# A change to a kernel

A Trainium2 kernel in raw Bass. Each change is traced through the code before it is run; then its result is given, and at the end why.

## The inputs

From the reference program:

~~~python
kernel_name = 'mk_lm_tower_d1_tok_ids768_r4_3e7bb3'
~~~

The reference program's inputs, by name, type and shape:

~~~text
x: int32 [64, 128]
fside_BSS_adj_cooc: float32 [64, 128, 128]
itok_BS_1_30519: int32 [64, 128]
fside_BSS_adj_het: float32 [64, 128, 128]
itok_BS_0_30521: int32 [64, 128]
fside_BSS_adj_isg: float32 [64, 128, 128]
itok_BS_1_30520: int32 [64, 128]
L0_tok_word_emb: float32 [30522, 192]
L0_tok_pos_emb: float32 [128, 192]
L0_tok_W_cooc: float32 [16, 192]
L0_tok_b_cooc: float32 [16]
L0_tok_W_het: float32 [16, 192]
L0_tok_b_het: float32 [16]
L0_tok_W_isg: float32 [16, 192]
L0_tok_b_isg: float32 [16]
L0_tok_W_proj: float32 [192, 240]
L0_tok_b_proj: float32 [192]
L0_tok_ln_gamma: float32 [192]
L0_tok_ln_beta: float32 [192]
L0_attn_w1: float32 [16, 3]
L0_attn_b1: float32 [16]
L0_attn_w2: float32 [16, 16]
L0_attn_b2: float32 [16]
L0_attn_w3: float32 [192, 16]
L0_attn_b3: float32 [192]
L0_attn_freq: float32 [16]
L0_attn_deltas_abs: float32 [192]
L0_attn_bias: float32 [192]
L0_ffn_Wr: float32 [8, 192]
L0_ffn_Wi: float32 [8, 768, 192]
L0_ffn_bi: float32 [8, 768]
L0_ffn_Wo: float32 [8, 192, 768]
L0_ffn_bo: float32 [8, 192]
~~~

## The kernel

This version passes the check below. Parts that the changes do not touch are left out, as marked.

~~~python
from contextlib import ExitStack
import concourse.bass as bass
from concourse import mybir
B, S, D = 64, 128, 192
V = 30522
GRAPHS, GD = 3, 16
E, F = 8, 768
D0 = 128
D1 = D - D0
PG = D1 + GRAPHS * GD
Q = 4
NQ = B // Q
FC = F // 128
WI, WO = 2 * F, FC * D
WE = WI + WO
UP, DOWN = WI + FC, WO + D
BLOB = UP + DOWN
XROW = 2 * D + 4
TS = 256
NT = (2 * B * S + E * (TS - 1)) // TS
NC = NT * TS // 128
CC = 8
NCH = D // CC
RING = 4
KG = GRAPHS * Q
QG = 4
GRP = QG * Q
NG = NQ // QG
XR = D // D1
HC = D // 2
PIECES = ((0, 8), (8, 24), (32, 32))
GROUPS = ((0, 32), (32, 32))
HALF = B // 2
W3 = 3
WB = 2
ROUNDS = -(-NT // WB)
AHEAD = 3
RX = 4
TG = 16
TB = B // TG
PICKS = 2 * TB
ID_0 = float((127 + 7 - B) * S)
NFFT = 2 * S
EPS_TOK, EPS_LN = 1e-12, 1e-5
TWO_PI = 6.283185307179586
C1 = 6.28125
C2 = 0.0019350051879882812
C3 = TWO_PI - C1 - C2
MAGIC = 12582912.0
SPARE = TS
def tower(nc, t, out):
    fp32, bf16, i32, u32 = mybir.dt.float32, mybir.dt.bfloat16, mybir.dt.int32, mybir.dt.uint32
    ALU, ACT, AX = mybir.AluOpType, mybir.ActivationFunctionType, mybir.AxisListType
    ctx = ExitStack()
    with ctx:
        def sb(name, shape, dt=fp32):
            return ctx.enter_context(nc.sbuf_tensor(name, shape, dt))
        def sem(name):
            return ctx.enter_context(nc.semaphore(name))
        def repeat(ap, at, n):
            dims = [list(d) for d in ap.ap]
            dims.insert(at, [0, n])
            return bass.AP(tensor=ap.tensor, offset=ap.offset, ap=dims)
        def reverse(ap):
            dims = [list(d) for d in ap.ap]
            step, n = dims[-1]
            dims[-1] = [-step, n]
            return bass.AP(tensor=ap.tensor, offset=ap.offset + step * (n - 1), ap=dims)
        def after(eng, semaphore, value):
            if not isinstance(value, int) or value > 0:
                eng.wait_ge(semaphore, value)
        def steps(eng, n, body, first=1, last=0):
            for it in range(first):
                body(it)
            with eng.Fori(first, n - last) as it:
                body(it)
            for it in range(n - last, n):
                body(it)
        out_rows = out[0:B * S, :].rearrange("(b s) d -> b s d", s=S)
        kpad_d = nc.dram_tensor("kpad_d", (D, NFFT), fp32).ap()
        xtab_d = nc.dram_tensor("xtab_d", (B * S, XROW // 2), fp32).ap()
        blob_d = nc.dram_tensor("blob_d", (E, 128, BLOB), fp32).ap()
        def parts(room):
            up_w, down_w = room[:, 0:UP], room[:, UP:BLOB]
            return (up_w[:, 0:WI // 2].bitcast(bf16), up_w[:, WI // 2:WI].bitcast(bf16), up_w[:, WI:UP],
                    down_w[:, 0:WO // 2].bitcast(bf16), down_w[:, WO // 2:WO].bitcast(bf16), down_w[:, WO:DOWN])
        ident = sb("ident", [128, 128])
        identb = sb("identb", [128, 128], bf16)
        tri = sb("tri", [128, 128], bf16)
        ones_b = sb("ones_b", [128, 128], bf16)
        zero_f = sb("zero_f", [128, 2, D])
        iota_f = sb("iota_f", [128, 256])
        iota_r = sb("iota_r", [128, NC, 2], bf16)
        cst = sb("cst", [128, 128 + 128 + 256 + 128 + 1 + NC + 2 * TG])
        powers = cst[:, 641 + NC:641 + NC + 2 * TG].rearrange("p (k g) -> p k g", k=2)
        mean_w = sb("mean_w", [128, Q])
        cs = sb("cs", [128, 2, KG])
        ids_i = sb("ids_i", [128, 1 + GRAPHS, B], i32)
        wp0 = sb("wp0", [128, D])
        wp1 = sb("wp1", [PG, D])
# ... lines 101 to 134 left out
        U = U_room[:, 0:D * B]
# ... lines 136 to 152 left out
        def carve(n):
            at[0] += n
            assert at[0] <= 2 * GRAPHS * Q * D
            return rt[:, at[0] - n:at[0]]
        oh = carve(2 * E * B).rearrange("p (k b e) -> p k b e", k=2, e=E)
        sl = carve(E * B).rearrange("p (b e) -> p b e", e=E)
        ohb = sb("ohb", [128, E * B], bf16)
        cum = sb("cum", [128, E * B], bf16)
        def of_group(room, g):
            first, n = GROUPS[g]
            return room[:, E * first:E * (first + n)].rearrange("p (e b) -> p e b", e=E)
        cnt = carve(4 * E).rearrange("p (a e) -> p a e", a=4)
        slot = carve(2 * B)
        sloti = carve(3 * 2 * B).bitcast(i32).rearrange("p (a k b) -> p a k b", a=3, k=2)
        slq = sb("slq", [128, TG, 2, TB], bf16)
        slp = sb("slp", [128, TG, 2, TB], bf16)
        cnti = sb("cnti", [128, 2, E], i32)
        row_k = sb("row_k", [128, NC])
        row_o = carve(NC)
        id_f = carve(NC)
        id_g = sb("id_g", [128, NC], i32)
        id_s = sb("id_s", [128, NC], i32)
        eidr = carve(1)
        eid = sb("eid", [1, NT], i32)
        tp = old_adj[:, 0:2 * CC * 128].rearrange("p (a c t) -> p a c t", a=2, c=CC)
        seg = wst[:, 1600:1600 + E * HALF].rearrange("p (e b) -> p e b", e=E)
        hot_p = wst[:, 0:1024].bitcast(bf16).rearrange("p (a m n i) -> p a m n i", a=2, m=PICKS // 2, i=2)
        hot_q = old_adj[:, 0:NC * PICKS].bitcast(bf16).rearrange("p (a m n i) -> p a m n i", a=2, m=PICKS // 2, i=2)
        hot_s = old_adj[:, NC * PICKS:2 * NC * PICKS].bitcast(bf16).rearrange("p (a m n i) -> p a m n i", a=2, m=PICKS // 2, i=2)
        def sums(i):
            return bank[5 + i // 2][:, (i % 2) * NC:(i % 2 + 1) * NC]
        wbuf = [U_room[:, w * BLOB:(w + 1) * BLOB] for w in range(WB)]
        flat = Hs[:, :, :].rearrange("p b d -> p (b d)")
        at_h = [0]
        def carve_h(n):
            at_h[0] += n
            assert at_h[0] <= D * B
            return flat[:, at_h[0] - n:at_h[0]]
        hf = [carve_h(FC * TS).rearrange("p (f n) -> p f n", f=FC) for _ in range(W3)]
        hh = [carve_h(FC * TS // 2).bitcast(bf16).rearrange("p (f n) -> p f n", f=FC) for _ in range(W3)]
        hl = [carve_h(FC * TS // 2).bitcast(bf16).rearrange("p (f n) -> p f n", f=FC) for _ in range(W3)]
        yo = carve_h(RX * 2 * D).rearrange("p (a h d) -> p a h d", a=RX, h=2)
        xg_f = blob[:, 0:RX * XROW].rearrange("p (a h x) -> p a h x", a=RX, h=2)
        xs = wst[:, 0:2 * 2 * D].bitcast(bf16).rearrange("p (a h x) -> p a h x", a=2, h=2)
        xgT = blob[:, RX * XROW:RX * XROW + W3 * 3 * TS // 2].bitcast(bf16).rearrange("p (a c n) -> p a c n", a=W3, c=3)
        wk = sb("wk", [128, W3, 2])
        bank = [ctx.enter_context(nc.psum_tensor(f"bank{i}", [128, 512], fp32)) for i in range(8)]
# ... lines 200 to 214 left out
        pool_turn = sem("pool_turn")
# ... lines 216 to 240 left out
        xrow_out = sem("xrow_out")
        h_out = sem("h_out")
        xn_t = sem("xn_t")
        var_ready = sem("var_ready")
# ... lines 245 to 262 left out
        table = sem("table")
        ids_done = sem("ids_done")
        wi_in = [sem(f"wi_in{w}") for w in range(WB)]
        wo_in = [sem(f"wo_in{w}") for w in range(WB)]
        xg_in = [sem(f"xg_in{x}") for x in range(RX)]
        x_hi = sem("x_hi")
        x_lo = sem("x_lo")
        xg_t = sem("xg_t")
        xgT_ready = sem("xgT_ready")
        up = sem("up")
        gelu = sem("gelu")
        hid = sem("hid")
        down = sem("down")
        biased = sem("biased")
        yo_ready = sem("yo_ready")
        scat = [sem(f"scat{h}") for h in range(2)]
        block = ctx.enter_context(nc.Block())
        N_LOADS = 17
        def store_expert(eng, e):
            eng.wait_ge(w_lo, e + 1)
            eng.dma_start(blob_d[bass.ds(e, 1), :, :].rearrange("e p x -> p (e x)"), blob[:, :]).then_inc(w_out, 16)
        @block.sync
        def _(sp):
            n = [0]
            def load(dst, src):
                n[0] += 1
                sp.dma_start(dst, src).then_inc(loaded, 16)
            sp.dma_start(ids_i[:, :, :], t["ids"].rearrange("p (j b) -> p j b", j=1 + GRAPHS)).then_inc(ids_in, 16)
            load(cst[:, :], t["cst"])
            load(wp0[:, :], t["WpT"][0:D0, :])
            load(wp1[:, :], t["WpT"][D0:D0 + PG, :])
            load(pos[:, :], t["pos"])
            load(bproj[:, :], t["b_proj"].partition_broadcast(128))
            load(scale_shift[:, :], t["gamma_beta"].partition_broadcast(128))
# ... lines 297 to 309 left out
            load(net[0:3, 19 + D:35 + D + S], t["net_in"])
            assert n[0] == N_LOADS, n[0]
            def load_adj(i, p):
                for j in range(GRAPHS):
                    sp.dma_start(adj_s[:, p, j, :, :].rearrange("p r h -> p (r h)"),
                                 t["adj"][j][bass.ds(i * Q, Q), :, :].rearrange("b (c r) h -> (b c) (r h)", r=Q)).then_inc(adj_in[p], 16)
            def load_expert(e):
                sp.dma_start(wst[:, :], t["wsrc"][bass.ds(e, 1), :, :].rearrange("e p x -> p (e x)")).then_inc(w_in, 16)
                bi, bo = parts(blob)[2], parts(blob)[5]
                sp.dma_start(bi, t["bi"][bass.ds(e, 1), :, :].rearrange("e p x -> p (e x)")).then_inc(w_in, 16)
                sp.dma_start(bo,
                              t["bo"][bass.ds(e, 1), :, :].rearrange("e o x -> o (e x)").to_broadcast([128, D])).then_inc(w_in, 16)
# ... lines 322 to 324 left out
            with sp.Fori(0, NQ // 2 - 1) as it:
# ... lines 326 to 328 left out
                sp.wait_ge(w_out, 16 * (it + 1))
                sp.sem_inc(sp_turn, 1)
                load_expert(it + 1)
            sp.wait_ge(kready, 2)
# ... lines 333 to 335 left out
            def load_toep(c, s):
                src = bass.AP(tensor=kpad_d.tensor, offset=c * (CC * NFFT), ap=[[1, 128], [NFFT, CC], [1, 128]])
                sp.dma_start(toep[:, s, :, :], src).then_inc(toep_in[s], 16)
# ... lines 339 to 342 left out
            with sp.Fori(1, NCH // RING) as it:
                for s in range(RING):
                    sp.wait_ge(turned, it * RING + s + 1 - RING)
                    load_toep(it * RING + s, s)
            def store_rows(g):
                sp.dma_start(out_rows[bass.ds(g * GRP, GRP), :, :].rearrange("b s d -> s b d"),
                             Hs[:, bass.ds(g * GRP, GRP), :]).then_inc(h_out, 16)
            def store_inputs(g):
                sp.wait_ge(wts_done, g // 2 + 1)
                sp.sem_inc(sp_turn, 1)
                sp.wait_ge(ln_done, QG * (g + 1))
                sp.sem_inc(sp_turn, 1)
                sp.dma_start(xtab_d[bass.ds(g * (GRP * S), GRP * S), :].rearrange("(b s) x -> s b x", s=S),
                             xrow_f[:, bass.ds(g * GRP, GRP), :]).then_inc(xrow_out, 16)
            sp.wait_ge(cast_done, 1)
            sp.dma_start(out[B * S:B * S + SPARE, :].rearrange("(a p) d -> p a d", a=2),
                         zero_f[:, :, :]).then_inc(h_out, 16)
            sp.wait_ge(conv_read, NCH)
            for g in range(NG):
                store_rows(g)
            for g in range(NG):
                store_inputs(g)
            sp.wait_ge(w_out, 16 * E)
            sp.wait_ge(xrow_out, 16 * NG)
            sp.wait_ge(eid_done, 1)
            def expert(q):
                return sp.value_load(eid[0:1, bass.ds(q, 1)], min_val=0, max_val=E - 1)
            def load_up(e, w):
                sp.dma_start(wbuf[w][:, 0:UP], blob_d[bass.ds(e, 1), :, 0:UP].rearrange("e p x -> p (e x)")).then_inc(wi_in[w], 16)
            def load_down(e, w):
                sp.dma_start(wbuf[w][:, UP:BLOB], blob_d[bass.ds(e, 1), :, UP:BLOB].rearrange("e p x -> p (e x)")).then_inc(wo_in[w], 16)
            for w in range(WB):
                load_up(expert(w), w)
                load_down(expert(w), w)
            def reload_up(q, w):
                e, held = expert(q), expert(q - WB)
                sp.wait_ge(gelu, FC // 2 * (q - WB + 1))
                sp.sem_inc(sp_turn, 1)
                with sp.If(e != held):
                    load_up(e, w)
                with sp.Else():
                    sp.sem_inc(wi_in[w], 16)
            def reload_down(q, w):
                e, held = expert(q), expert(q - WB)
                sp.wait_ge(biased, q - WB + 1)
                sp.sem_inc(sp_turn, 1)
                with sp.If(e != held):
                    load_down(e, w)
                with sp.Else():
                    sp.sem_inc(wo_in[w], 16)
            def reload(it):
                for w in range(WB):
                    q = WB * it + w
                    if isinstance(q, int) and q >= NT:
                        break
                    reload_up(q, w)
                    if not (isinstance(q, int) and q == WB):
                        reload_down(q - 1, 1 - w)
            reload(1)
            with sp.Fori(2, ROUNDS - 1) as it:
                reload(it)
            reload(ROUNDS - 1)
            reload_down(NT - 1, (NT - 1) % WB)
            sp.wait_ge(h_out, 16 * (NG + 1))
            for h in range(2):
                sp.wait_ge(scat[h], 16 * NT)
        @block.gpsimd
        def _(pool):
            def gathers(i):
                p = i % 2
                if i > 0:
                    pool.wait_ge(ev_in[1 - p][1], 16 * Q * ((i - 1) // 2 + 1))
                after(pool, emb_t, i - 1)
                for b in range(Q):
                    pool.indirect_dma_start(emb_g[:, p, b, :], None, t["word_emb"],
                                            bass.IndirectOffsetOnAxis(ap=ids_i[:, 0, i * Q + b:i * Q + b + 1], axis=0)).then_inc(emb_in[p], 16)
                after(pool, gvec, i - 1)
                for j in range(GRAPHS):
                    landed = emb_in[p] if j < 2 else ev_in[p][0]
                    if j > 0:
                        pool.wait_ge(landed, 16 * Q * (i // 2 + 1))
                    for b in range(Q):
                        pool.indirect_dma_start(ev_g[:, p, j, b, :], None, t["word_emb"],
                                                bass.IndirectOffsetOnAxis(ap=ids_i[:, 1 + j, i * Q + b:i * Q + b + 1], axis=0)).then_inc(ev_in[p][j], 16)
            pool.wait_ge(ids_in, 16)
            for i in range(NQ):
                gathers(i)
            for c in range(D0 // CC, NCH):
                k = c * CC - D0
                pool.wait_ge(conv_read, c + 1)
                nc.gpsimd.tensor_copy(rest_h[:, :, k:k + CC], Hs[:, :, c * CC:(c + 1) * CC]).then_inc(rest_done, 1)
            def fetch(q):
                after(pool, hid, q - RX + 1)
                for h in range(2):
                    pool.indirect_dma_start(xg_f[:, q % RX, h, :], None, xtab_d,
                                            bass.IndirectOffsetOnAxis(ap=id_g[:, 2 * q + h:2 * q + h + 1], axis=0)).then_inc(xg_in[q % RX], 16)
            def add_rows(q):
                for h in range(2):
                    after(pool, scat[h], 16 * q)
                pool.wait_ge(yo_ready, q + 1)
                for h in range(2):
                    pool.indirect_dma_start(out, bass.IndirectOffsetOnAxis(ap=id_s[:, 2 * q + h:2 * q + h + 1], axis=0), yo[:, q % RX, h, :], None,
                                            compute_op=ALU.add).then_inc(scat[h], 16)
            pool.wait_ge(xrow_out, 16 * NG)
            pool.wait_ge(w_out, 16 * E)
            pool.wait_ge(ids_done, 1)
            for q in range(AHEAD):
                fetch(q)
            pool.wait_ge(h_out, 16 * (NG + 1))
            for q in range(NT):
                if q + AHEAD < NT:
                    fetch(q + AHEAD)
                if q >= 2:
                    add_rows(q - 2)
            for q in range(NT - 2, NT):
                add_rows(q)
        @block.tensor
        def _(pe):
            mm = nc.tensor.matmul
            pe.wait_ge(loaded, 16 * N_LOADS)
            mm(bank[7][0:16, 0:128], w1T, net_z, start=True, stop=True).then_inc(filt_step, 1)
            nc.tensor.transpose(bank[1][:, 0:128], pos[:, 0:D0], cst[:, 0:128])
            nc.tensor.transpose(bank[1][0:D1, 128:256], pos[:, D0:D], cst[:, 0:128]).then_inc(pos_t, 1)
            pe.wait_ge(pos_ts, 1)
            mm(bank[2][:, 0:D], posT0[:, :], wp0[:, :], start=True, stop=False)
# ... lines 468 to 473 left out
            def filter_layer(n):
                pe.wait_ge(filt_in, n)
                if n == 1:
                    mm(bank[7][0:16, 128:256], w2T, sinb[:, 3, :], start=True, stop=True).then_inc(filt_step, 1)
                else:
                    mm(bank[7][:, 256:384], w3T[:, 0:D0], sinb[:, 4, :], start=True, stop=True)
                    mm(bank[7][0:D1, 384:512], w3T[:, D0:D], sinb[:, 4, :], start=True, stop=True).then_inc(filt_step, 1)
                    pe.wait_ge(kready, 2)
            def column_means(i, p):
                pe.wait_ge(summed, i + 1)
                after(pe, cs_ready, i)
                for j in range(GRAPHS):
                    k = p * KG + j * Q
                    last = mm(bank[0][:, k:k + Q], adj_s[:, p, j, 0, :], mean_w[:, :], start=True, stop=True)
                last.then_inc(colsum, 1)
            def turn_embeddings(it, i, p):
                after(pe, xt_ready, i)
                pe.wait_ge(emb_in[p], 16 * Q * (it + 1))
                for b in range(Q):
                    nc.tensor.transpose(bank[1][:, b * 128:(b + 1) * 128], emb_g[:, p, b, 0:D0], ident[:, :])
                    last = nc.tensor.transpose(bank[2][0:D1, b * 128:(b + 1) * 128], emb_g[:, p, b, D0:D], ident[:, :])
                last.then_inc(emb_t, 1)
            def graph_vectors(it, i, p):
                pe.wait_ge(cs_ready, i + 1)
                after(pe, gfeat_ready, i)
                for j in range(GRAPHS):
                    pe.wait_ge(ev_in[p][j], 16 * Q * (it + 1))
                    for b in range(Q):
                        k = j * Q + b
                        mm(bank[3][:, k:k + 1], ev_g[:, p, j, b, 0:D0], cs[:, p, k:k + 1], start=True, stop=True)
                        last = mm(bank[3][:, 16 + k:17 + k], ev_g[:, p, j, b, D - 128:D], cs[:, p, k:k + 1], start=True, stop=True)
                last.then_inc(gvec, 1)
            def graph_features(i):
                pe.wait_ge(gt_ready, i + 1)
                for j in range(GRAPHS):
                    for c in range(2):
                        last = mm(bank[3][:, 256:256 + Q], wg[:, c, j, :], gt_s[:, c, j * Q:(j + 1) * Q],
                                  start=j == 0 and c == 0, stop=j == GRAPHS - 1 and c == 1)
                last.then_inc(gfeat, 1)
            def project(i, p):
                after(pe, proj_read, i - 1)
                pe.wait_ge(gfeat_ready, i + 1)
                for b in range(Q):
                    ps = bank[4 + 2 * p + b // 2][:, (b % 2) * D:(b % 2 + 1) * D]
                    mm(ps, xt0[:, p, b * 128:(b + 1) * 128], wp0[:, :], start=True, stop=False)
                    last = mm(ps, xt1[0:PG, p, b * 128:(b + 1) * 128], wp1[:, :], start=False, stop=True)
                last.then_inc(proj, 1)
# ... lines 521 to 537 left out
            def chunk(it, s):
                c = it * RING + s
                pe.wait_ge(turned, c + 1)
                for k in range(CC):
                    n = 2 if k < CC - 1 else 1
                    last = mm(bank[6 + s % 2][:, k * B:(k + n) * B], tp[:, s % 2, k, :],
                              Ut[:, bass.ds(c * CC + k, n), :].rearrange("p c b -> p (c b)"), start=True, stop=True)
                last.then_inc(conv, 1)
# ... lines 546 to 566 left out
            def score(i):
                p = i % 2
                g = next(k for k, (first, n) in enumerate(GROUPS) if i * Q < first + n)
                pe.wait_ge(xnT_ready, i + 1)
                after(pe, chosen, g - 1)
                for h in range(Q // 2):
                    at_h = (i * Q - GROUPS[g][0] + 2 * h) * E
                    for r in range(XR):
                        last = mm(bank[3 + g % 2][:, at_h:at_h + 128], xnT[:, p, XR * h + r, :], wr[:, r, :], start=r == 0, stop=r == XR - 1)
                last.then_inc(logits, 1)
            def rank(g):
                pe.wait_ge(hot_ready, g + 1)
                first, n = GROUPS[g]
                place = bank[7][:, E * first:E * (first + n)]
                by_row = lambda ap: ap.rearrange("p e b -> p b e")
                mm(place, tri[:, :], by_row(of_group(ohb, g)), start=True, stop=False)
                last = mm(place, ones_b[:, :], by_row(of_group(cum, g)), start=False, stop=g == 0)
                for k in range(g):
                    ends = of_group(cum, k)[:, :, GROUPS[k][1] - 1]
                    last = mm(place, ones_b[:, :], repeat(ends, 1, n), start=False, stop=k == g - 1)
                last = mm(bank[0][:, 0:E], ones_b[:, :], of_group(cum, g)[:, :, n - 1], start=g == 0, stop=g == len(GROUPS) - 1)
                last.then_inc(ranks, 1)
# ... lines 589 to 613 left out
            def turn_rows(q):
                pe.wait_ge(x_lo, q + 1)
                for h in range(2):
                    for c in range(3):
                        last = nc.tensor.transpose(xT_ps[:, c * TS + h * 128:c * TS + h * 128 + 128],
                                                   xs[:, q % 2, h, c * 128:(c + 1) * 128], identb[:, :])
                last.then_inc(xg_t, 1)
# ... lines 621 to 663 left out
        def _(act):
# ... lines 665 to 668 left out
            def filter_sine(n):
                act.wait_ge(filt_arg, n + 1)
                f(sinb[:, 3 + n, :], sinb[:, 2, :], ACT.Sin).then_inc(filt_in, 1)
            def filter_decay():
                trow = cst[:, 512:640]
                f(dec[:, 0, :], trow, ACT.Exp, scale=filt[:, 0, 3:4])
                f(dec[0:D1, 1, :], trow[0:D1, :], ACT.Exp, scale=filt[0:D1, 1, 3:4]).then_inc(dec_done, 1)
# ... lines 676 to 678 left out
            def column_copy(i, p):
                act.wait_ge(colsum, i + 1)
                after(act, gvec, i - 1)
                f(cs[:, p, :], bank[0][:, p * KG:(p + 1) * KG], ACT.Copy).then_inc(cs_ready, 1)
            def embedding_copy(i, p):
                act.wait_ge(emb_t, i + 1)
                after(act, proj, i - 1)
                f(xt0[:, p, :], bank[1][:, :], ACT.Copy)
                f(xt1[0:D1, p, :], bank[2][0:D1, :], ACT.Copy).then_inc(xt_ready, 1)
            def graphs(i, p):
                act.wait_ge(gvec, i + 1)
                f(gt_s[:, 0, :], bank[3][:, 0:KG], ACT.Copy)
                f(gt_s[:, 1, :], bank[3][:, 16:16 + KG], ACT.Copy).then_inc(gt_ready, 1)
                act.wait_ge(gfeat, i + 1)
                f(xt1[D1:PG, p, :].rearrange("p (b s) -> p b s", b=Q), repeat(bank[3][D1:PG, 256:256 + Q], 2, 128), ACT.Relu,
                  bias=gbias[D1:PG, :]).then_inc(gfeat_ready, 1)
            def normal(i, p):
                act.wait_ge(ln_ready, i + 1)
                for b in range(Q):
                    last = f(Ut[:, :, bass.ds(i * Q + b, 1)].rearrange("p c b -> p (c b)"),
                             Hs[:, bass.ds(i * Q + b, 1), :].rearrange("p b d -> p (b d)"), ACT.Identity,
                             scale=ln2[:, p, 0, b:b + 1], bias=ln2[:, p, 1, b:b + 1])
                last.then_inc(rows_done, 1)
            def split_hi(e):
                act.wait_ge(w_in, 48 * (e + 1))
                f(parts(blob)[0], wst[:, 0:WI], ACT.Copy)
                f(parts(blob)[3], wst[:, WI:WE], ACT.Copy).then_inc(w_hi, 1)
# ... lines 706 to 723 left out
            def turn(it, s):
                act.wait_ge(toep_in[s], 16 * (it + 1))
                after(act, conv, it * RING + s - 1)
                f(tp[:, s % 2, :, :], reverse(toep[:, s, :, :]), ACT.Copy).then_inc(turned, 1)
# ... lines 728 to 735 left out
            def seeds(k):
                first, n = PIECES[k]
                b = slice(first, first + n)
                act.wait_ge(var_ready, k + 1)
                f(seed[:, 1, b], seed[:, 0, b], ACT.Sqrt, scale=-2.0).then_inc(seed_ready, 1)
            def turned_for(b):
                return max(0, min(NQ, -(-((b + 1) * XROW // 2 - 72 * B) // (Q * D1))))
            def row_part(b):
                if b % Q == 0:
                    act.wait_ge(moments_done, next(k for k, (first, n) in enumerate(PIECES) if b < first + n) + 1)
                last = f(xrow_f[:, b, 0:D], Hs[:, b, :], ACT.Identity, scale=ln3[:, 0, b:b + 1], bias=ln3[:, 1, b:b + 1])
                if b % Q == Q - 1:
                    last.then_inc(ln_done, 1)
            def turned_parts(i):
                p = i % 2
                src = (bank[1], bank[2]) if p == 0 else (bank[5], bank[6])
                act.wait_ge(xn_t, i + 1)
                after(act, logits, i - 1)
                f(xnT[:, p, 0:4, :], src[0][:, :].rearrange("p (c n) -> p c n", c=4), ACT.Copy)
                f(xnT[:, p, 4:6, :], src[1][:, 0:256].rearrange("p (c n) -> p c n", c=2), ACT.Copy).then_inc(xnT_ready, 1)
            def gap_exp(h):
                act.wait_ge(gap_ready, h + 1)
                b = slice(h * HALF, (h + 1) * HALF)
                f(wsm[:, 1, b], wsm[:, 0, b], ACT.Exp).then_inc(exp_done, 1)
# ... lines 760 to 783 left out
            def row_hi(q):
                act.wait_ge(xg_in[q % RX], 32 * (q // RX + 1))
                after(act, xg_t, q - 1)
                f(xs[:, q % 2, :, 0:D], xg_f[:, q % RX, :, 0:D], ACT.Copy).then_inc(x_hi, 1)
            row_hi(0)
            act.wait_ge(h_out, 16 * (NG + 1))
            def hidden(q, w):
                bi = parts(wbuf[q % WB])[2]
                for c in range(0, FC, 2):
                    act.wait_ge(up, FC // 2 * q + c // 2 + 1)
                    for d in (c, c + 1):
                        ps = bank[2 + c // 2][:, (d % 2) * TS:(d % 2 + 1) * TS]
                        f(hh[w][:, d, :], ps, ACT.Gelu, bias=bi[:, d:d + 1])
                        last = f(hf[w][:, d, :], ps, ACT.Gelu, bias=bi[:, d:d + 1])
                    last.then_inc(gelu, 1)
# ... lines 799 to 804 left out
        def _(dve):
# ... lines 806 to 832 left out
            v.tensor_scalar(filt[:, 0, 3:4], filt[:, 0, 0:1], -1.0, None, ALU.mult)
            v.tensor_scalar(filt[0:D1, 1, 3:4], filt[0:D1, 1, 0:1], -1.0, None, ALU.mult).then_inc(cast_done, 1)
            def filter_argument(n):
                dve.wait_ge(filt_step, n + 1)
# ... lines 837 to 851 left out
            def filter_taps():
                dve.wait_ge(filt_step, 3)
                dve.wait_ge(dec_done, 1)
                for c, n in ((0, D0), (1, D1)):
                    kk = kT[0:n, c, 0:S]
                    v.tensor_scalar(kk, bank[7][0:n, 256 + 128 * c:384 + 128 * c], filt[0:n, c, 1:2], 1.0 / NFFT, ALU.add, ALU.mult)
                    fence()
                    v.tensor_tensor(kk, kk, dec[0:n, c, :], ALU.mult)
                    fence()
                    v.tensor_tensor(kT[0:n, c, S - 1:S], kT[0:n, c, S - 1:S], filt[0:n, c, 2:3], ALU.add).then_inc(kready, 1)
# ... lines 862 to 886 left out
            def aggregate(n):
                fence()
                for b in range(n):
                    v.bn_aggr(mv[:, b, :], stats[:, b, :])
                fence()
            def moments(n, src):
                for b in range(n):
                    v.bn_stats(stats[:, b, :], src(b))
                aggregate(n)
# ... lines 896 to 916 left out
            def split_lo(e):
                dve.wait_ge(w_hi, e + 1)
                hi_up, lo_up, _, hi_down, lo_down, _ = parts(blob)
                v.tensor_tensor(lo_up, wst[:, 0:WI], hi_up, ALU.subtract)
                v.tensor_tensor(lo_down, wst[:, WI:WE], hi_down, ALU.subtract).then_inc(w_lo, 1)
            def row_sums(i, p, turn):
                dve.wait_ge(adj_in[p], 16 * GRAPHS * turn)
                a = adj_s[:, p, :, :, :]
                v.tensor_tensor(a[:, :, 0:2, :], a[:, :, 0:2, :], a[:, :, 2:4, :], ALU.add)
                fence()
                v.tensor_tensor(a[:, :, 0, :], a[:, :, 0, :], a[:, :, 1, :], ALU.add).then_inc(summed, 1)
# ... lines 928 to 930 left out
            def pairs(it):
                if not (isinstance(it, int) and it == NQ // 2 - 1):
                    row_sums(2 * it + 2, 0, it + 2)
                rows(2 * it, 0)
                if isinstance(it, int) and it == 0:
                    filter_argument(1)
                    filter_taps()
                if not (isinstance(it, int) and it > 0):
                    split_lo(it)
                if not (isinstance(it, int) and it == NQ // 2 - 1):
                    row_sums(2 * it + 3, 1, it + 2)
                rows(2 * it + 1, 1)
# ... lines 943 to 948 left out
            def add_conv(it, s):
                c = it * RING + s
                dve.wait_ge(conv, c + 1)
                h = Hs[:, :, bass.ds(c * CC, CC)]
                v.tensor_tensor(h, h, bank[6 + s % 2][:, :].rearrange("p (c b) -> p b c", b=B), ALU.add).then_inc(conv_read, 1)
            fence()
            def block_stats(r, places):
                for b in places:
                    v.bn_stats(hstats[:, b, r, :], Hs[:, b:b + 1, r * D1:(r + 1) * D1].rearrange("p b d -> p (b d)"))
# ... lines 958 to 970 left out
            def variances(k):
                first, n = PIECES[k]
                block_stats(2, range(first, first + n))
                fence()
                for b in range(first, first + n):
                    v.bn_aggr(hmv[:, b, :], hstats[:, b, :, :])
                fence()
                b = slice(first, first + n)
                v.tensor_scalar(seed[:, 0, b], hmv[:, b, 1], EPS_LN, -0.5, ALU.add, ALU.mult).then_inc(var_ready, 1)
# ... lines 980 to 993 left out
            def choices(g):
# ... lines 995 to 1000 left out
                for k in range(2):
                    v.tensor_reduce(best[:, k, 0:n], src, AX.X, ALU.max)
                    fence()
                    v.tensor_tensor(pick[:, 0, 0:n, :], src, repeat(best[:, k, 0:n], 2, E), ALU.is_equal)
                    fence()
                    v.tensor_tensor(pick[:, 0, 0:n, :], pick[:, 0, 0:n, :], rev, ALU.mult)
                    fence()
                    v.tensor_reduce(best[:, 2 + k, 0:n], pick[:, 0, 0:n, :], AX.X, ALU.max)
                    fence()
                    v.tensor_tensor(oh[:, k, b, :], rev, repeat(best[:, 2 + k, 0:n], 2, E), ALU.is_equal)
                    fence()
                    if k == 0:
# ... lines 1013 to 1016 left out
            def hot_sum(g):
                first, n = GROUPS[g]
                b = slice(first, first + n)
                flat_e = lambda ap: ap.rearrange("p e b -> p (e b)")
                v.tensor_tensor(of_group(ohb, g).rearrange("p e b -> p b e"), oh[:, 0, b, :], oh[:, 1, b, :], ALU.add)
                fence()
                v.tensor_tensor_scan(flat_e(of_group(cum, g)), flat_e(seg), flat_e(of_group(ohb, g)), 0.0,
                                     ALU.mult, ALU.add).then_inc(hot_ready, 1)
            def gaps(h):
                b = slice(h * HALF, (h + 1) * HALF)
                v.tensor_tensor(wsm[:, 0, b], wsm[:, 0, b], ln3[:, 0, b], ALU.mult).then_inc(gap_ready, 1)
            def shares(h):
                b = slice(h * HALF, (h + 1) * HALF)
                dve.wait_ge(exp_done, h + 1)
                v.tensor_scalar(wsm[:, 2, b], wsm[:, 1, b], 1.0, None, ALU.add)
                fence()
                v.reciprocal(wsm[:, 3, b], wsm[:, 2, b])
                fence()
                v.tensor_copy(xrow_f[:, b, D], wsm[:, 3, b])
                v.scalar_tensor_tensor(xrow_f[:, b, D + 1], wsm[:, 1, b], 1.0, wsm[:, 3, b], ALU.subtract, ALU.mult).then_inc(wts_done, 1)
# ... lines 1037 to 1050 left out
            dve.wait_ge(ranks, len(GROUPS))
            v.tensor_scalar(cnti[:, 0, :], bank[0][:, 0:E], float(TS - 1), None, ALU.add)
            fence()
            v.tensor_scalar(cnti[:, 1, :], cnti[:, 0, :], 8, None, ALU.logical_shift_right)
            fence()
            v.tensor_copy(cnt[:, 1, :], cnti[:, 1, :])
# ... lines 1057 to 1059 left out
            v.tensor_tensor(cnt[:, 3, :], cnt[:, 2, :], cnt[:, 1, :], ALU.subtract)
            v.tensor_scalar(cnt[:, 0, :], cnt[:, 2, :], cst[:, 640:641], None, ALU.is_le)
            fence()
            v.tensor_reduce(eidr, cnt[:, 0, :], AX.X, ALU.add).then_inc(experts_at, 1)
            v.scalar_tensor_tensor(sl, repeat(cnt[:, 3, :], 1, B), float(TS), bank[7][:, :].rearrange("p (b e) -> p b e", e=E), ALU.mult, ALU.add)
            fence()
            v.tensor_tensor(oh, oh, repeat(sl, 1, 2), ALU.mult)
            fence()
            v.tensor_reduce(slot, oh.rearrange("p k b e -> p (k b) e"), AX.X, ALU.add)
            fence()
            v.tensor_copy(sloti[:, 0, :, :].rearrange("p k b -> p (k b)"), slot)
            fence()
            v.tensor_scalar(sloti[:, 1, :, :], sloti[:, 0, :, :], 7, None, ALU.logical_shift_right)
            v.tensor_scalar(sloti[:, 2, :, :], sloti[:, 0, :, :], 127, None, ALU.bitwise_and)
            fence()
            for a, places in ((1, slq), (2, slp)):
                v.tensor_copy(places[:, :, :, :], sloti[:, a, :, :].rearrange("p k (t g) -> p g k t", g=TG))
            fence()
            def one_hot(out, places, g, width):
                here = places[:, g, :, :].rearrange("p k (m i) -> p (k m) i", i=2)
                return v.tensor_tensor(out, repeat(iota_r[:, 0:width, :], 1, PICKS // 2), repeat(here, 2, width), ALU.is_equal)
            for g in range(TG):
                after(dve, hot_s_ready, g - 1)
                one_hot(hot_q[:, g % 2, :, :, :], slq, g, NC).then_inc(hot_q_ready, 1)
                after(dve, pick_used, g - 1)
                one_hot(hot_p[:, g % 2, :, :, :], slp, g, 128).then_inc(hot_p_ready, 1)
                if g == 1:
                    dve.wait_ge(eid_turned, 1)
                    v.tensor_scalar(eid[:, :], bank[1][0:1, 0:NT], float(E - 1), None, ALU.min).then_inc(eid_done, 1)
            dve.wait_ge(table, 1)
            v.tensor_scalar(id_f, sums(0), 2.0 ** -B, None, ALU.mult)
            for i in range(1, TB):
                fence()
                v.scalar_tensor_tensor(id_f, sums(i), 2.0 ** (TG * i - B), id_f, ALU.mult, ALU.add)
            fence()
            v.tensor_scalar(id_s[:, :], id_f.bitcast(i32), 16, None, ALU.logical_shift_right)
            fence()
            v.tensor_copy(id_f, id_s[:, :])
            fence()
            v.tensor_scalar(row_o, id_f, 0.5, None, ALU.is_lt)
            v.tensor_scalar(row_k[:, :], id_f, ID_0 + B * S - 0.5, None, ALU.is_gt)
            fence()
            v.tensor_scalar(id_f, id_f, ID_0, 0.0, ALU.subtract, ALU.max)
            v.tensor_tensor(row_o, row_o, cst[:, 641:641 + NC], ALU.mult)
            fence()
            v.scalar_tensor_tensor(id_f, row_k[:, :], -float(B * S), id_f, ALU.mult, ALU.add)
            fence()
            v.tensor_copy(id_g[:, :], id_f)
            v.tensor_tensor(id_s[:, :], id_f, row_o, ALU.add)
            fence()
            dve.sem_inc(ids_done, 1)
            def row_lo(q):
                dve.wait_ge(x_hi, q + 1)
                rows, split = xg_f[:, q % RX, :, :], xs[:, q % 2, :, :]
                v.tensor_tensor(split[:, :, D:D + D1], rows[:, :, D0:D], split[:, :, D0:D], ALU.subtract)
                v.tensor_tensor(split[:, :, D + D1:2 * D], rows[:, :, 0:D0], split[:, :, 0:D0], ALU.subtract).then_inc(x_lo, 1)
            def transposed(q, w):
                dve.wait_ge(xg_t, q + 1)
                v.tensor_copy(xgT[:, w, :, :], bank[0][:, :].bitcast(bf16)[:, 0:3 * TS].rearrange("p (c n) -> p c n", c=3)).then_inc(xgT_ready, 1)
            def weights(q, w):
                for h in range(2):
                    v.scalar_tensor_tensor(wk[:, w, h:h + 1], xg_f[:, q % RX, h, D + 1:D + 2], row_k[:, 2 * q + h:2 * q + h + 1],
                                           xg_f[:, q % RX, h, D:D + 1], ALU.mult, ALU.add)
            def split_hidden(q, w, blocks):
                for c in blocks:
                    dve.wait_ge(gelu, FC // 2 * q + c // 2 + 1)
                    last = v.tensor_tensor(hl[w][:, c:c + 2, :], hf[w][:, c:c + 2, :], hh[w][:, c:c + 2, :], ALU.subtract)
                return last
            def bias_out(q):
                w, x = q % W3, q % RX
                for h in range(2):
                    after(dve, scat[h], 16 * (q - RX + 1))
                dve.wait_ge(down, q + 1)
                v.tensor_tensor(yo[:, x, :, :], bank[5 + w][:, 0:2 * D].rearrange("p (h d) -> p h d", h=2),
                                repeat(parts(wbuf[q % WB])[5], 1, 2), ALU.add).then_inc(biased, 1)
                fence()
                for h in range(2):
                    last = v.tensor_scalar(yo[:, x, h, :], yo[:, x, h, :], wk[:, w, h:h + 1], None, ALU.mult)
                last.then_inc(yo_ready, 1)
            row_lo(0)
            transposed(0, 0)
            dve.wait_ge(h_out, 16 * (NG + 1))
            for q in range(NT):
                weights(q, q % W3)
                if q + 1 < NT:
                    row_lo(q + 1)
                after(dve, down, q - W3 + 1)
                if q == 0:
                    transposed(1, 1)
                split_hidden(q, q % W3, (0, 2))
                if 0 < q < NT - 1:
                    transposed(q + 1, (q + 1) % W3)
                split_hidden(q, q % W3, (4,)).then_inc(hid, 1)
                if q > 0:
                    bias_out(q - 1)
            bias_out(NT - 1)
def kernel(**inputs):
    import numpy as np
    import concourse.bacc as bacc
    from concourse.bass_utils import run_bass_kernel_spmd
    a = {k: np.asarray(x) for k, x in inputs.items()}
    L = "L0_tok_"
    t = np.linspace(0.0, 1.0, S).astype(np.float32)
    w = 2.0 * np.pi * np.linspace(0.0, float(S - 1), S) / S
    zT = np.stack([t, np.cos(1e-4 * w), -np.sin(1e-4 * w)]).astype(np.float32)[:, ::-1]
    r = np.arange(128, dtype=np.float32)
    cst = np.concatenate([np.eye(128, dtype=np.float32), (r[:, None] < r[None, :]).astype(np.float32),
                          np.tile(np.arange(256, dtype=np.float32), (128, 1)), np.tile(t[::-1], (128, 1)), r[:, None],
                          (B * S + r[:, None] + 128 * (np.arange(NC) % 2)[None, :]).astype(np.float32),
                          np.ldexp(np.float32(128) + r[:, None], np.concatenate([np.arange(TG) + B * k for k in range(2)])[None, :])
                          .astype(np.float32)], axis=1)
    Wi, Wo = a["L0_ffn_Wi"], a["L0_ffn_Wo"]
    wiT = Wi.transpose(0, 2, 1)
    rest = wiT[:, D0:, :]
    wsrc = np.concatenate([wiT[:, :D0, :], np.concatenate([rest, rest], axis=1),
                           Wo.transpose(0, 2, 1).reshape(E, FC, 128, D).transpose(0, 2, 1, 3).reshape(E, 128, FC * D)], axis=2)
    ids = np.stack([a["x"], a["itok_BS_1_30519"], a["itok_BS_0_30521"], a["itok_BS_1_30520"]])
    col = lambda x: x[:, None]
    arrays = {
        "ids": ids.transpose(2, 0, 1).reshape(S, -1),
        "cst": cst,
        "adj0": a["fside_BSS_adj_cooc"], "adj1": a["fside_BSS_adj_het"], "adj2": a["fside_BSS_adj_isg"],
        "word_emb": a[L + "word_emb"], "pos": a[L + "pos_emb"], "WpT": a[L + "W_proj"].T,
        "b_proj": a[L + "b_proj"], "gamma_beta": np.concatenate([a[L + "ln_gamma"], a[L + "ln_beta"]]),
        "WgT": np.concatenate([a[L + "W_cooc"].T, a[L + "W_het"].T, a[L + "W_isg"].T], axis=1),
        "gbias": col(np.concatenate([a[L + "b_cooc"], a[L + "b_het"], a[L + "b_isg"]])),
        "WrT": a["L0_ffn_Wr"].T,
        "filt": np.stack([a["L0_attn_deltas_abs"], a["L0_attn_b3"], a["L0_attn_bias"]], axis=1),
        "net": np.concatenate([a["L0_attn_w2"].T, a["L0_attn_w3"].T,
                               np.stack([a["L0_attn_b1"], a["L0_attn_b2"], a["L0_attn_freq"]], axis=1)], axis=1),
        "net_in": np.concatenate([a["L0_attn_w1"].T, zT], axis=1),
        "wsrc": wsrc, "bi": a["L0_ffn_bi"].reshape(E, FC, 128).transpose(0, 2, 1), "bo": a["L0_ffn_bo"][:, None, :],
    }
    nc = bacc.Bacc("TRN2", target_bir_lowering=False, num_devices=1)
    feeds, handles = {}, {}
    for name, x in arrays.items():
        feeds[f"in_{name}"] = np.ascontiguousarray(x)
        handles[name] = nc.dram_tensor(f"in_{name}", x.shape, mybir.dt.from_np(x.dtype), kind="ExternalInput").ap()
    handles["adj"] = [handles[f"adj{j}"] for j in range(GRAPHS)]
    out = nc.dram_tensor("out_0", (B * S + SPARE, D), mybir.dt.float32, kind="ExternalOutput").ap()
    tower(nc, handles, out)
    res = run_bass_kernel_spmd(nc, [feeds], core_ids=[0])
    return res.results[0]["out_0"][0:B * S].reshape(B, S, D)
~~~

## The check

Each version is built for the chip and then run in the instruction-level simulator with its race detector on. The run must end, and the outputs must be finite and agree with the reference within bounds. A version can fail by a data race, a semaphore race, a deadlock, NaN or inf, wrong values, a read of memory that it has not written, or a refusal by the build. The simulator fills memory that was never written with NaN and refuses most reads of bytes that still belong to an earlier tile.

## Change 1, to the kernel above

~~~diff
--- before.py
+++ after.py
@@ -47,7 +47,8 @@
 C2 = 0.0019350051879882812
 C3 = TWO_PI - C1 - C2
 MAGIC = 12582912.0
-SPARE = TS
+SPARE = 2 * TS
+LATE = 8
 def tower(nc, t, out):
     fp32, bf16, i32, u32 = mybir.dt.float32, mybir.dt.bfloat16, mybir.dt.int32, mybir.dt.uint32
     ALU, ACT, AX = mybir.AluOpType, mybir.ActivationFunctionType, mybir.AxisListType
@@ -174,6 +175,8 @@
         id_s = sb("id_s", [128, NC], i32)
         eidr = carve(1)
         eid = sb("eid", [1, NT], i32)
+        marks = sb("marks", [1, 3, LATE])
+        late = sb("late", [1, LATE], i32)
         tp = old_adj[:, 0:2 * CC * 128].rearrange("p (a c t) -> p a c t", a=2, c=CC)
         seg = wst[:, 1600:1600 + E * HALF].rearrange("p (e b) -> p e b", e=E)
         hot_p = wst[:, 0:1024].bitcast(bf16).rearrange("p (a m n i) -> p a m n i", a=2, m=PICKS // 2, i=2)
@@ -275,9 +278,11 @@
         down = sem("down")
         biased = sem("biased")
         yo_ready = sem("yo_ready")
-        scat = [sem(f"scat{h}") for h in range(2)]
+        scat = [[sem(f"scat{h}{a}") for a in range(2)] for h in range(2)]
         block = ctx.enter_context(nc.Block())
         N_LOADS = 17
+        def landed_by(q):
+            return 16 * (q // 2 + 1)
         def store_expert(eng, e):
             eng.wait_ge(w_lo, e + 1)
             eng.dma_start(blob_d[bass.ds(e, 1), :, :].rearrange("e p x -> p (e x)"), blob[:, :]).then_inc(w_out, 16)
@@ -355,8 +360,8 @@
                 sp.dma_start(xtab_d[bass.ds(g * (GRP * S), GRP * S), :].rearrange("(b s) x -> s b x", s=S),
                              xrow_f[:, bass.ds(g * GRP, GRP), :]).then_inc(xrow_out, 16)
             sp.wait_ge(cast_done, 1)
-            sp.dma_start(out[B * S:B * S + SPARE, :].rearrange("(a p) d -> p a d", a=2),
-                         zero_f[:, :, :]).then_inc(h_out, 16)
+            sp.dma_start(out[B * S:B * S + SPARE, :].rearrange("(a p) d -> p a d", p=128),
+                         repeat(zero_f[:, 0, :], 1, SPARE // 128)).then_inc(h_out, 16)
             sp.wait_ge(conv_read, NCH)
             for g in range(NG):
                 store_rows(g)
@@ -405,7 +410,8 @@
             reload_down(NT - 1, (NT - 1) % WB)
             sp.wait_ge(h_out, 16 * (NG + 1))
             for h in range(2):
-                sp.wait_ge(scat[h], 16 * NT)
+                for a in range(2):
+                    sp.wait_ge(scat[h][a], landed_by(NT - 2 + a))
         @block.gpsimd
         def _(pool):
             def gathers(i):
@@ -437,17 +443,23 @@
                     pool.indirect_dma_start(xg_f[:, q % RX, h, :], None, xtab_d,
                                             bass.IndirectOffsetOnAxis(ap=id_g[:, 2 * q + h:2 * q + h + 1], axis=0)).then_inc(xg_in[q % RX], 16)
             def add_rows(q):
+                before = held[q] if q in held else landed_by(q - 1)
                 for h in range(2):
-                    after(pool, scat[h], 16 * q)
+                    if q > 1:
+                        pool.wait_ge(scat[h][q % 2], landed_by(q - 2))
+                    if q > 0:
+                        pool.wait_ge(scat[h][(q - 1) % 2], before)
+                        pool.sem_inc(pool_turn, 1)
                 pool.wait_ge(yo_ready, q + 1)
                 for h in range(2):
                     pool.indirect_dma_start(out, bass.IndirectOffsetOnAxis(ap=id_s[:, 2 * q + h:2 * q + h + 1], axis=0), yo[:, q % RX, h, :], None,
-                                            compute_op=ALU.add).then_inc(scat[h], 16)
+                                            compute_op=ALU.add).then_inc(scat[h][q % 2], 16)
             pool.wait_ge(xrow_out, 16 * NG)
             pool.wait_ge(w_out, 16 * E)
             pool.wait_ge(ids_done, 1)
             for q in range(AHEAD):
                 fetch(q)
+            held = {NT - LATE + k: pool.value_load(late[0:1, k:k + 1], min_val=landed_by(NT - LATE - 3), max_val=landed_by(NT - 2)) for k in range(LATE)}
             pool.wait_ge(h_out, 16 * (NG + 1))
             for q in range(NT):
                 if q + AHEAD < NT:
@@ -1086,6 +1098,18 @@
                 if g == 1:
                     dve.wait_ge(eid_turned, 1)
                     v.tensor_scalar(eid[:, :], bank[1][0:1, 0:NT], float(E - 1), None, ALU.min).then_inc(eid_done, 1)
+            raw = bank[1][0:1, :]
+            assert (NT - LATE) % 2 == 1
+            v.tensor_copy(marks[:, 0, :], raw[:, NT - LATE:NT])
+            fence()
+            v.tensor_tensor(marks[:, 1, :], raw[:, NT - LATE - 1:NT - 1], marks[:, 0, :], ALU.not_equal)
+            fence()
+            v.scalar_tensor_tensor(marks[:, 2, :], marks[:, 0, :], E - 0.5, marks[:, 1, :], ALU.is_lt, ALU.mult)
+            fence()
+            v.tensor_tensor(marks[:, 1, :].rearrange("o (k i) -> o k i", i=2), marks[:, 2, :].rearrange("o (k i) -> o k i", i=2),
+                            repeat(cst[0:1, 256:256 + LATE // 2], 2, 2), ALU.add)
+            fence()
+            v.tensor_scalar(late[:, :], marks[:, 1, :], 16.0, float(landed_by(NT - LATE - 3)), ALU.mult, ALU.add)
             dve.wait_ge(table, 1)
             v.tensor_scalar(id_f, sums(0), 2.0 ** -B, None, ALU.mult)
             for i in range(1, TB):
@@ -1128,7 +1152,8 @@
             def bias_out(q):
                 w, x = q % W3, q % RX
                 for h in range(2):
-                    after(dve, scat[h], 16 * (q - RX + 1))
+                    if q >= RX:
+                        dve.wait_ge(scat[h][q % 2], landed_by(q - RX))
                 dve.wait_ge(down, q + 1)
                 v.tensor_tensor(yo[:, x, :, :], bank[5 + w][:, 0:2 * D].rearrange("p (h d) -> p h d", h=2),
                                 repeat(parts(wbuf[q % WB])[5], 1, 2), ALU.add).then_inc(biased, 1)
@@ -1165,7 +1190,7 @@
     r = np.arange(128, dtype=np.float32)
     cst = np.concatenate([np.eye(128, dtype=np.float32), (r[:, None] < r[None, :]).astype(np.float32),
                           np.tile(np.arange(256, dtype=np.float32), (128, 1)), np.tile(t[::-1], (128, 1)), r[:, None],
-                          (B * S + r[:, None] + 128 * (np.arange(NC) % 2)[None, :]).astype(np.float32),
+                          (B * S + r[:, None] + 128 * (np.arange(NC) % (SPARE // 128))[None, :]).astype(np.float32),
                           np.ldexp(np.float32(128) + r[:, None], np.concatenate([np.arange(TG) + B * k for k in range(2)])[None, :])
                           .astype(np.float32)], axis=1)
     Wi, Wo = a["L0_ffn_Wi"], a["L0_ffn_Wo"]
~~~

### Trace

1. The diff, hunk by hunk.
- `SPARE = 2 * TS` doubles the pad rows of `out` to 512. `LATE = 8` is new.
- `marks` [1,3,8] fp32 and `late` [1,8] i32 are new in SBUF, 96 and 32 bytes.
- `scat` becomes `scat[h][a]`, four semaphores. `landed_by(q) = 16 * (q // 2 + 1)`.
- The zero store covers 512 rows with a repeated `zero_f[:, 0, :]`.
- The closing SP waits use `scat[h][a]` against `landed_by(NT - 2 + a)`.
- `add_rows` waits on both parities, with `held[q]` for late tiles, and increments `pool_turn`. The DMA increments `scat[h][q % 2]`.
- `held` loads eight registers from `late`.
- DVE computes `marks` and `late` from `bank[1]` and `cst`.
- `bias_out` waits on `scat[h][q % 2]`.
- The pad-row column of `cst` uses `% (SPARE // 128)`.

2. Constants. 2·B·S = 16384 and E·(TS−1) = 2040, summing to 18424; divided by 256 this gives NT = 71. NC = 142. NT − LATE = 63, which is odd, so `assert (NT - LATE) % 2 == 1` holds. Tiles run 0..70.

3. Zero store. The destination `out[8192:8704]` viewed "(a p) d -> p a d" with p=128 has shape 128×4×192. The source `repeat(zero_f[:, 0, :], 1, 4)` has the same shape with a step of 0 on the read side. The Trainium skill's DMA page allows a source to repeat. `h_out` still gets one 16 from it, so the total of 16·(NG+1) stands. `out` is declared with B·S + SPARE rows, so the store is in bounds.

4. Pad rows. Tile q uses columns 2q and 2q+1. For q=0 the offsets are 0 and 128; for q=1 they are 256 and 384; for q=70, columns 140 and 141 give n%4 = 0 and 1. Adjacent tiles therefore pad into disjoint rows, and tiles of equal parity share them. The highest row is 8192+511, within the output.

5. DVE additions. `raw = bank[1][0:1, :]` holds the expert count per tile, already waited for through `eid_turned` at g == 1. Columns 62..70 are read, inside the 0:NT that `eid` reads. Does PE rewrite bank 1 before these reads? Some PE lines are left out; the printed FFN work uses bank 0, banks 2 to 4 and banks 5 to 7, so no printed line rewrites it. Each instruction has at most one PSUM input, which VectorE permits. All operands start at partition 0. Each dependent step has a `fence()` between.

6. Values of `late`. `cst[0:1, 256:260]` is 0,1,2,3, and `repeat(..., 2, 2)` makes shape 1×4×2, giving k//2. `late[k] = 16 * (m + k // 2) + landed_by(60)`, and landed_by(60) = 496. For k=0 (q=63) it is 496 or 512, which are landed_by(60) and landed_by(62). For k=1 (q=64) it is 496 or 512, landed_by(61) and landed_by(63). For k=7 (q=70) it is 544 or 560, landed_by(67) and landed_by(69). The bounds 496..560 given to `value_load` hold. The load follows `pool.wait_ge(ids_done, 1)`, and the DVE raises `ids_done` after later fences, so `late` is written first.

7. May tile q skip tile q−1 when m=0? With m=0 either both tiles belong to one expert, whose real rows are distinct tokens, or tile q is beyond the last expert and holds only pads. Pads of adjacent tiles are disjoint by step 4. The destination bytes do not meet. Tile q−2 is always waited for through `pool.wait_ge(scat[h][q % 2], landed_by(q - 2))`. The two `h` scatters of a tile were already concurrent into distinct rows.

8. Shared semaphore with two DMAs in flight? The Trainium skill's DMA page warns that a later DMA's early increments can fill an earlier count. Here tile q is issued only after `scat[h][q % 2]` reaches landed_by(q−2), so one DMA at a time is open per semaphore. At q=2 the wait is 16 on parity 0; at q=40, 16·20 = 320; at q=70, landed_by(68) = 560, equal to the 35 even tiles 0..68. No ambiguity.

9. `yo` reuse. `bias_out(4)` waits `scat[h][0] >= landed_by(0)` = 16, meaning tile 0 landed. `bias_out(70)` waits for landed_by(66) = 544 on parity 0, which is 34 even tiles, 0..66. That matches slot q % 4, and the next tile of that parity cannot start early by step 8.

10. Progress of Pool. Tile 1 waits parity 0 for 16, which tile 0 supplies. Tile 70 waits parity 1 for at most 560, which odd tiles 1..69 supply (35·16). Pool and DVE both reach their ends.

11. The closing SP waits. Final totals are: parity 0 receives tiles 0, 2, ..., 70, that is 36 tiles and 576; parity 1 receives tiles 1, 3, ..., 69, that is 35 tiles and 560. SP runs `sp.wait_ge(scat[h][a], landed_by(NT - 2 + a))`. For a=0 the argument is 69 and the value is 16·(34+1) = 560. For a=1 the argument is 70 and the value is 16·(35+1) = 576.

12. Does `NT - 2 + a` have parity a? Only for even NT. With NT = 71 the pairing is crossed: a=0 takes tile 69, an odd tile, and a=1 takes tile 70, an even one. So `scat[0][1]` is asked for 576 while `.then_inc(scat[h][q % 2], 16)` is its only source, and that ends at 560. No other printed line increments it. SP waits for ever. The companion wait, 560 on parity 0, would also end one scatter short.

13. Could the count be off, with a 36th odd tile? `for q in range(NT - 2, NT)` adds 69 and 70, and the main loop adds `q - 2` for q = 2..70, that is 0..68. Each tile is added once, 71 in all. The count stands.

14. Remaining places. `pool_turn` receives 2·70 plain increments and no printed line waits on it. The added 128 bytes of SBUF per partition are small. The new `cst` column keeps its shape.

15. Weighing. Skipped waits on `out` touch disjoint rows, and `late`, `held` and the parity waits close. The final wait on `scat[0][1]` for 576 against a supply of 560 is certain on every schedule and for every input. The forecast is that all tiles are processed and the run then never ends on SP.

Verdict before the run: it deadlocks (chance of passing: 3 in 100).

### Result

The version deadlocked.

~~~text
DeadlockException: Deadlock detected!
simulate(): machine quiescent with 5 timeline(s) still parked — deadlock:
  The program has branches, so an instruction said to be still to come may never run.
  Core 0: SP is stuck at I-636 (EventSemaphore): scat01 (Sem194) is 560 and must be >= 576. Everything found on this core that adds to it has run; PL I-2966 (DMACopy, kernel.py:455) is the last in program order.
  Core 0: PL is stuck at I-14546 (EventSemaphore, just after kernel.py:455): barrier_Pool_Activation_PE_DVE_SP_gather (Sem96) is 3 and must be >= 4. SP I-14543 (Drain) would add 1, but comes 2 instructions after I-636, where SP is stuck.
  Core 0: DVE is stuck at I-14542 (EventSemaphore, just after kernel.py:1162): barrier_Pool_Activation_PE_DVE_SP_release (Sem97) is 0 and must be >= 1. PL I-14547 (EventSemaphore) would add 4, but comes 1 instruction after I-14546, where PL is stuck.
  Core 0: ACT is stuck at I-14538 (EventSemaphore, just after kernel.py:809): barrier_Pool_Activation_PE_DVE_SP_release (Sem97) is 0 and must be >= 1. PL I-14547 (EventSemaphore) would add 4, but comes 1 instruction after I-14546, where PL is stuck.
  Core 0: PE is stuck at I-14540 (EventSemaphore, just after kernel.py:665): barrier_Pool_Activation_PE_DVE_SP_release (Sem97) is 0 and must be >= 1. PL I-14547 (EventSemaphore) would add 4, but comes 1 instruction after I-14546, where PL is stuck.
~~~

## Trying a fix

Step 12 found it: SP's parked wait at I-636 is `scat01` at 560 against 576. `sp.wait_ge(scat[h][a], landed_by(NT - 2 + a))` must take its semaphore's parity from the same tile as its count. `add_rows` and `bias_out` already pair them correctly.

~~~diff
--- before.py
+++ after.py
@@ -412,5 +412,5 @@
             for h in range(2):
                 for a in range(2):
-                    sp.wait_ge(scat[h][a], landed_by(NT - 2 + a))
+                    sp.wait_ge(scat[h][(NT - 2 + a) % 2], landed_by(NT - 2 + a))
         @block.gpsimd
         def _(pool):
~~~

With NT = 71, the closing waits ask odd parity for 560 and even parity for 576, exactly the totals of 35 and 36 tiles, for both values of h. No count, space or increment changes. The remaining risk is wrong values that the deadlock hid, in the skipped waits or the computation of `late`; the disjoint pad rows and the tile q−2 waits make that unlikely. Chance of passing: 92 in 100.

The patched version passed the check.

The run confirms that the repaired waits end and that outputs and the race detector pass with the skipped waits in place; the patched version was not run on a chip. The patch cures the fault: each semaphore is now waited on for its own full total. It adds no order beyond the completion of every scatter, gives up no part of the change, and the printed code shows no other place to mend.

## Why change 1 failed

A closing wait that alone must see all the work counted on a semaphore has to ask for exactly what the code adds to it: less can let the wait end with work in flight, more never ends. Before the change one semaphore per `h` took every scatter, so `16 * NT` was its whole supply whether NT was odd or even. A chip would hang too (not run), since the Trainium skill's hang page lists unsatisfiable semaphore waits as a cause.

The trace in hindsight. The forecast of a deadlock was right, and steps 11 and 12 decided it.

Step 7's "distinct tokens" leans on `choices`, which is partly left out, and step 5's claim about bank 1 covers printed lines only. The patched version keeps those parts unchanged, so its pass supports both for the checked inputs in the simulator. Step 12's second finding, the parity 0 wait "one scatter short", never surfaced by itself; the patched version does not have it, as it waits there for all 36 even tiles.

To carry over. When one completion semaphore is split into several, by tile parity here, compute each one's total for the real tile count, odd here, and compare it with the closing wait on that same semaphore.
